# First hand-synchronised Bass kernel for the whole token tower: LoRA embedding lookup, layer norm with attention projection, and layer norm with an FP8-rounded FFN, software-pipelined over 64 token tiles

A Trainium2 kernel in raw Bass, reviewed for correctness before it was run.

## The reference

~~~python
import numpy as np
import jax
import jax.numpy as jnp
def _softmax(x, axis=-1):
    return jax.nn.softmax(x, axis=axis)
def _gelu(x):
    return jax.nn.gelu(x, approximate=True)
def _silu(x):
    return jax.nn.silu(x)
def _sigmoid(x):
    return jax.nn.sigmoid(x)
def _layernorm(x, axis=-1, eps=1e-05):
    m = jnp.mean(x, axis=axis, keepdims=True)
    v = jnp.var(x, axis=axis, keepdims=True)
    return (x - m) / jnp.sqrt(v + eps)
def _scatter_add(tgt, idx, src, axis=0):
    return tgt.at[idx].add(src)
def _segment_sum(src, seg, n):
    return jax.ops.segment_sum(src, seg, n)
kernel_name = 'mk_lm_tower_d1_tok_ids2048_r4_3f160b'
def setup_inputs(seed: int=0):
    np.random.seed(seed)
    _w = jnp.asarray
    def _rec_inputs():
        import jax
        import jax.numpy as jnp
        _rk = jax.random.key(seed)
        x = jax.random.randint(jax.random.fold_in(_rk, 1), (16, 512), 0, 31999, jnp.int32)
        return x
    x = _rec_inputs()
    def _L0_tok_setup():
        import jax, jax.numpy as jnp
        import numpy as np
        VOCAB = 8000
        D = 512
        RANK = 16
        ALPHA = 32
        SCALING = ALPHA / RANK
        BATCH, SEQ = (4, 1024)
        key = jax.random.key(seed)
        k1, k2, k3, k4 = jax.random.split(key, 4)
        x = jax.random.randint(k1, (BATCH, SEQ), 0, VOCAB, dtype=jnp.int64 if jax.config.jax_enable_x64 else jnp.int32)
        embed_weight = jax.random.normal(k2, (VOCAB, D), dtype=jnp.float32)
        lora_A = jax.random.normal(k3, (VOCAB, RANK), dtype=jnp.float32) * 0.01
        lora_B = jax.random.normal(k4, (RANK, D), dtype=jnp.float32)
        return {'x': x, 'embed_weight': embed_weight, 'lora_A': lora_A, 'lora_B': lora_B}
    _L0_tok_all = _L0_tok_setup()
    _L0_tok_in = {k: v for k, v in _L0_tok_all.items() if k in ('embed_weight', 'lora_A', 'lora_B')}
    del _L0_tok_all
    def _L0_attn_setup():
        import jax, jax.numpy as jnp
        import numpy as np
        ETA = 0.01
        ALPHA = 0.95
        THRESHOLD = 1.0
        B, S, IN, OUT = (4, 512, 512, 512)
        def _reference_tuple_inner(x, W, target_W, delta_W):
            y = jnp.einsum('bsi,oi->bso', x, W + delta_W)
            predicted = jnp.einsum('bsi,oi->bso', x, target_W)
            teach = y - predicted
            surprise = jnp.mean(jnp.linalg.norm(teach, axis=-1))
            denom = jnp.float32(B * S)
            delta = jnp.einsum('bso,bsi->oi', teach, x) / denom
            new_delta_W = jnp.where(surprise > THRESHOLD, ALPHA * delta_W + ETA * delta, delta_W)
            return (y, new_delta_W)
        key = jax.random.key(seed)
        k1, k2, k3, k4 = jax.random.split(key, 4)
        bound = 1.0 / np.sqrt(IN)
        x = jax.random.normal(k1, (B, S, IN), dtype=jnp.float32)
        W = jax.random.uniform(k2, (OUT, IN), jnp.float32, -bound, bound)
        target_W = jax.random.uniform(k3, (OUT, IN), jnp.float32, -bound, bound)
        delta_W = 0.01 * jax.random.normal(k4, (OUT, IN), dtype=jnp.float32)
        return {'x': x, 'W': W, 'target_W': target_W, 'delta_W': delta_W}
    _L0_attn_all = _L0_attn_setup()
    _L0_attn_in = {k: v for k, v in _L0_attn_all.items() if k in ('W', 'target_W', 'delta_W')}
    del _L0_attn_all
    def _L0_ffn_setup():
        import jax, jax.numpy as jnp
        import numpy as np
        BLOCK = 128
        MAXVAL = 448.0
        def _quant_dequant(x_flat):
            xb = x_flat.reshape(-1, BLOCK)
            s = jnp.max(jnp.abs(xb), axis=1, keepdims=True) / MAXVAL
            q = (xb / s).astype(jnp.float8_e4m3fn)
            return (q.astype(jnp.float32) * s).reshape(x_flat.shape)
        key = jax.random.key(seed)
        k1, k2 = jax.random.split(key)
        B, T, D, OUT = (4, 1024, 512, 512)
        x = jax.random.normal(k1, (B, T, D), dtype=jnp.float32)
        limit = float(np.sqrt(6.0 / (D + OUT)))
        weight = jax.random.uniform(k2, (OUT, D), minval=-limit, maxval=limit, dtype=jnp.float32)
        return {'x': x, 'weight': weight}
    _L0_ffn_all = _L0_ffn_setup()
    _L0_ffn_in = {k: v for k, v in _L0_ffn_all.items() if k in ('weight',)}
    del _L0_ffn_all
    return {'x': x, 'L0_tok_embed_weight': _L0_tok_in['embed_weight'], 'L0_tok_lora_A': _L0_tok_in['lora_A'], 'L0_tok_lora_B': _L0_tok_in['lora_B'], 'L0_attn_W': _L0_attn_in['W'], 'L0_attn_target_W': _L0_attn_in['target_W'], 'L0_attn_delta_W': _L0_attn_in['delta_W'], 'L0_ffn_weight': _L0_ffn_in['weight']}
def reference(x, L0_tok_embed_weight, L0_tok_lora_A, L0_tok_lora_B, L0_attn_W, L0_attn_target_W, L0_attn_delta_W, L0_ffn_weight):
    import jax
    import jax.numpy as jnp
    def _L0_tok_ref(x, embed_weight, lora_A, lora_B):
        import jax, jax.numpy as jnp
        import numpy as np
        VOCAB = 8000
        D = 512
        RANK = 16
        ALPHA = 32
        SCALING = ALPHA / RANK
        BATCH, SEQ = (4, 1024)
        base = embed_weight[x]
        lora = jnp.einsum('bsr,rd->bsd', lora_A[x], lora_B) * SCALING
        return base + lora
    def _L0_attn_ref(x, W, target_W, delta_W):
        import jax, jax.numpy as jnp
        import numpy as np
        ETA = 0.01
        ALPHA = 0.95
        THRESHOLD = 1.0
        B, S, IN, OUT = (4, 512, 512, 512)
        def _reference_tuple_inner(x, W, target_W, delta_W):
            y = jnp.einsum('bsi,oi->bso', x, W + delta_W)
            predicted = jnp.einsum('bsi,oi->bso', x, target_W)
            teach = y - predicted
            surprise = jnp.mean(jnp.linalg.norm(teach, axis=-1))
            denom = jnp.float32(B * S)
            delta = jnp.einsum('bso,bsi->oi', teach, x) / denom
            new_delta_W = jnp.where(surprise > THRESHOLD, ALPHA * delta_W + ETA * delta, delta_W)
            return (y, new_delta_W)
        return _reference_tuple_inner(x, W, target_W, delta_W)[0]
    def _L0_ffn_ref(x, weight):
        import jax, jax.numpy as jnp
        import numpy as np
        BLOCK = 128
        MAXVAL = 448.0
        def _quant_dequant(x_flat):
            xb = x_flat.reshape(-1, BLOCK)
            s = jnp.max(jnp.abs(xb), axis=1, keepdims=True) / MAXVAL
            q = (xb / s).astype(jnp.float8_e4m3fn)
            return (q.astype(jnp.float32) * s).reshape(x_flat.shape)
        B, T, D = x.shape
        x_deq = _quant_dequant(x.reshape(-1)).reshape(B * T, D)
        w_deq = _quant_dequant(weight.reshape(-1)).reshape(weight.shape)
        out = x_deq @ w_deq.T
        return out.reshape(B, T, -1)
    h = _L0_tok_ref(x, L0_tok_embed_weight, L0_tok_lora_A, L0_tok_lora_B)
    h = h + _L0_attn_ref(_layernorm(h, axis=-1), L0_attn_W, L0_attn_target_W, L0_attn_delta_W)
    h = h + _L0_ffn_ref(_layernorm(h, axis=-1), L0_ffn_weight)
    return h
_drawn_inputs = setup_inputs
def setup_inputs(seed=0):
    import zlib
    import numpy as np
    out = dict(_drawn_inputs(seed))
    spreads = {}
    factors = {}
    for name, (base, spread) in spreads.items():
        noise = np.random.default_rng([zlib.crc32(name.encode()), seed]).standard_normal(out[name].shape)
        drawn = base * np.exp(spread * noise) if base else spread * noise
        out[name] = jnp.asarray(drawn.astype(out[name].dtype))
    for name, factor in factors.items():
        out[name] = (out[name] * factor).astype(out[name].dtype)
    return out
~~~

## The kernel

A first version; none has passed the check yet.

The kernel runs the whole tower in one pipelined pass over 64 tiles of 128 tokens, with every engine working on neighbouring tiles and ordered by counted semaphores. The first layer norm's mean is folded into centred weights, and float32r products are made accurate by splitting operands into a high part and a remainder, the remainder of `h0` being formed in PSUM. FP8 rounding is reproduced in fp32 by adding and removing a raster value whose ulp equals the FP8 step. Embedding and LoRA rows are gathered ahead by indirect DMA, and weight preparation borrows the PSUM banks before the loop reaches them.

~~~python
from contextlib import ExitStack
import concourse.bass as bass
from concourse import mybir
P = 128
ALU = mybir.AluOpType
ACT = mybir.ActivationFunctionType
AX = mybir.AxisListType
F32 = mybir.dt.float32
F32R = mybir.dt.float32r
BF16 = mybir.dt.bfloat16
I32 = mybir.dt.int32
LORA_SCALING = 2.0
EPS = 1e-5
FP8_MAX = 448.0
FP8_BITS = 4
FP8_SUBNORMAL_STEP = 2.0**-9
LIFT = 2.0 ** (24 - FP8_BITS)
RASTER_FLOOR = 1.5 * 2.0**23 * FP8_SUBNORMAL_STEP
def token_tower(
    nc: bass.Bass,
    x: bass.AP,
    embed: bass.AP,
    lora_a: bass.AP,
    lora_b: bass.AP,
    attn_w: bass.AP,
    attn_delta: bass.AP,
    ffn_w: bass.AP,
    out: bass.AP,
):
    V, D = embed.shape
    R = lora_a.shape[1]
    KC = D // P
    x_flat = x.rearrange("b s -> (b s)")
    TILES = x_flat.shape[0] // P
    PAIRS = TILES // 2
    assert 8 * R == P
    x_dram = x_flat.rearrange("(p i) -> p i", i=TILES)
    out_dram = out.rearrange("b s d -> (b s) d").rearrange("(p i) d -> p i d", i=TILES)
    with ExitStack() as ctx:
        def sb(name, shape, dt=F32):
            return ctx.enter_context(nc.sbuf_tensor(name, shape, dt))
        def psum(name):
            return ctx.enter_context(nc.psum_tensor(name, [P, D], F32))
        def sem(name):
            return ctx.enter_context(nc.semaphore(name))
        ident = sb("ident", [P, P])
        neg_ident_r = sb("neg_ident_r", [P, P], F32R)
        ident_b = sb("ident_b", [P, P], BF16)
        neg_ident_b = sb("neg_ident_b", [P, P], BF16)
        minus_half = sb("minus_half", [P, 1])
        ones = sb("ones", [P, 2 * 2 * R])
        ids_raw = sb("ids_raw", [P, TILES], I32)
        ids_wrap = sb("ids_wrap", [P, TILES])
        ids_sum = sb("ids_sum", [P, TILES])
        ids = sb("ids", [P, TILES], I32)
        lora_b8 = sb("lora_b8", [P, D])
        lora_bh = sb("lora_bh", [P, D], F32R)
        lora_bs = sb("lora_bs", [P, D], F32R)
        wa_in = sb("wa_in", [P, KC, D])
        wd_in = sb("wd_in", [P, KC, D])
        wa_sum = sb("wa_sum", [P, KC])
        wf_in = sb("wf_in", [P, KC, D])
        wf_max = sb("wf_max", [P, KC * KC])
        wf_scale = sb("wf_scale", [P, KC * KC])
        wf_inv = sb("wf_inv", [P, KC * KC])
        wf_v = sb("wf_v", [P, KC, D])
        wf_abs = sb("wf_abs", [P, KC, D], BF16)
        wf_raster = sb("wf_raster", [P, KC, D], BF16)
        wf_t = sb("wf_t", [P, KC, D])
        wf_q = sb("wf_q", [P, KC, D])
        wf_deq = sb("wf_deq", [P, KC, D])
        wa_hi = sb("wa_hi", [P, KC, D], F32R)
        wa_lo = sb("wa_lo", [P, KC, D], F32R)
        wf_hi = sb("wf_hi", [P, KC, D], F32R)
        wf_lo = sb("wf_lo", [P, KC, D], F32R)
        ids_base = sb("ids_base", [P, 2], I32)
        ids_lora = sb("ids_lora", [P, 2], I32)
        base = [sb(f"base{u}", [P, D]) for u in range(2)]
        a_rows = sb("a_rows", [P, 2, R])
        a_split = sb("a_split", [P, 2, 4, R], F32R)
        a_t = sb("a_t", [P, P], F32R)
        h0 = [sb(f"h0_{u}", [P, D]) for u in range(2)]
        sum0 = [sb(f"sum0_{u}", [P, 1]) for u in range(2)]
        ssq0 = [sb(f"ssq0_{u}", [P, 1]) for u in range(2)]
        var0 = [sb(f"var0_{u}", [P, 1]) for u in range(2)]
        rstd0 = [sb(f"rstd0_{u}", [P, 1]) for u in range(2)]
        hi_t = [sb(f"hi_t{u}", [P, KC, P], F32R) for u in range(2)]
        lo_t = [sb(f"lo_t{u}", [P, KC, P], F32R) for u in range(2)]
        h1 = [sb(f"h1_{u}", [P, D]) for u in range(2)]
        sum1 = [sb(f"sum1_{u}", [P, 1]) for u in range(2)]
        cen = sb("cen", [P, D])
        ssq1 = [sb(f"ssq1_{u}", [P, 1]) for u in range(2)]
        var1 = [sb(f"var1_{u}", [P, 1]) for u in range(2)]
        rstd1 = [sb(f"rstd1_{u}", [P, 1]) for u in range(2)]
        bmax = [sb(f"bmax{u}", [P, KC]) for u in range(2)]
        binv = sb("binv", [P, KC])
        v = sb("v", [P, D])
        v_abs = sb("v_abs", [P, D], BF16)
        raster = sb("raster", [P, D], BF16)
        bscale = [sb(f"bscale{u}", [P, KC]) for u in range(2)]
        q_t = sb("q_t", [P, KC, P], F32R)
        part0 = sb("part0", [P, D])
        acc0 = sb("acc0", [P, D])
        outb = [sb(f"outb{u}", [P, D]) for u in range(2)]
        junk = sb("junk", [P, D], BF16)
        junk1 = sb("junk1", [P, D], BF16)
        lora_ps = psum("lora_ps")
        ht_ps = psum("ht_ps")
        y_ps = psum("y_ps")
        qt_ps = psum("qt_ps")
        ffn_ps = [psum(f"ffn_ps{b}") for b in range(KC)]
        banks = [lora_ps, ht_ps, y_ps, qt_ps, *ffn_ps]
        ids_landed, attn_landed, ffn_landed, lorab_landed = map(
            sem, ("ids_landed", "attn_landed", "ffn_landed", "lorab_landed"))
        zeroed, consts_ready, ids_step, ids_ready = map(
            sem, ("zeroed", "consts_ready", "ids_step", "ids_ready"))
        lorab_hi, lorab_ready = map(sem, ("lorab_hi", "lorab_ready"))
        wa_step, wa_centred, wf_step, wf_abs_ready, wf_deq_ready = map(
            sem, ("wa_step", "wa_centred", "wf_step", "wf_abs_ready", "wf_deq_ready"))
        w_turned, w_hi_ready, w_lo_ready = map(sem, ("w_turned", "w_hi_ready", "w_lo_ready"))
        base_landed = [sem(f"base_landed{u}") for u in range(2)]
        a_landed = sem("a_landed")
        ids_set, ids_lora_set = sem("ids_set"), sem("ids_lora_set")
        a_hi_ready, a_split_ready = sem("a_hi_ready"), sem("a_split_ready")
        at_turned, at_ready = sem("at_turned"), sem("at_ready")
        lora_ready, h0_ready, ssq0_ready, var0_ready, rstd0_ready = map(
            sem, ("lora_ready", "h0_ready", "ssq0_ready", "var0_ready", "rstd0_ready"))
        ht_ready, hi_ready, rest_ready, lo_ready, y_ready = map(
            sem, ("ht_ready", "hi_ready", "rest_ready", "lo_ready", "y_ready"))
        h1_ready, cen_ready, ssq1_ready, var1_ready, rstd1_ready = map(
            sem, ("h1_ready", "cen_ready", "ssq1_ready", "var1_ready", "rstd1_ready"))
        bmax_ready, binv_ready, v_ready, v_abs_ready, raster_ready, bscale_ready = map(
            sem, ("bmax_ready", "binv_ready", "v_ready", "v_abs_ready", "raster_ready", "bscale_ready"))
        qt_turned, qt_ready = sem("qt_turned"), sem("qt_ready")
        ffn_ready = [sem(f"ffn_ready{b}") for b in range(KC)]
        part0_ready, acc_ready = sem("part0_ready"), sem("acc_ready")
        added = [acc_ready] + [sem(f"added{b}") for b in range(1, KC)]
        out_ready = added[-1]
        stored = [sem(f"stored{u}") for u in range(2)]
        def tile(k, u, d=0):
            return k + (u + d) // 2, (u + d) % 2
        def exists(k, u):
            return not isinstance(k, int) or 0 <= 2 * k + u < TILES
        def wait(eng, s, value):
            if not isinstance(value, int) or value > 0:
                eng.wait_ge(s, value)
        FIRST, LAST = -4, TILES
        LOOP = (1, PAIRS - 2)
        def steps(eng, step, before=None):
            for i in range(FIRST, 2 * LOOP[0]):
                if before:
                    before(i)
                step(i // 2, i % 2)
            with eng.Fori(*LOOP) as k:
                step(k, 0)
                step(k, 1)
            for i in range(2 * LOOP[1], LAST + 1):
                step(i // 2, i % 2)
        block = ctx.enter_context(nc.Block())
        @block.sync
        def _(sp):
            sp.dma_start(ids_raw[:], x_dram).then_inc(ids_landed, 16)
            for g in range(P // R):
                sp.dma_start(lora_b8[g * R:(g + 1) * R, :], lora_b).then_inc(lorab_landed, 16)
            sp.dma_start(wa_in[:], attn_w.rearrange("(c p) k -> p c k", p=P)).then_inc(attn_landed, 16)
            sp.dma_start(wd_in[:], attn_delta.rearrange("(c p) k -> p c k", p=P)).then_inc(attn_landed, 16)
            sp.dma_start(wf_in[:], ffn_w.rearrange("(c p) k -> p c k", p=P)).then_inc(ffn_landed, 16)
            def step(k, u):
                k, u = tile(k, u, -1)
                if exists(k, u):
                    wait(sp, out_ready, 2 * k + u + 1)
                    sp.dma_start(out_dram[:, bass.ds(2 * k + u, 1), :], outb[u][:].unsqueeze(1))\
                      .then_inc(stored[u], 16)
            steps(sp, step)
            for u in range(2):
                sp.wait_ge(stored[u], 16 * PAIRS)
        @block.gpsimd
        def _(pool):
            n = 0
            for t, fill in ((ident, 1.0), (ident_b, 1.0), (neg_ident_b, -1.0)):
                n += 1
                pool.memset(t[:], 0.0).then_inc(zeroed, 1)
                pool.wait_ge(zeroed, n)
                pool.affine_select(out=t[:], in_=t[:], compare_op=ALU.not_equal, fill=fill, base=0,
                                   pattern=[[-1, P]], channel_multiplier=1).then_inc(consts_ready, 1)
            pool.memset(minus_half[:], -0.5).then_inc(consts_ready, 1)
            pool.memset(ones[:], 1.0).then_inc(consts_ready, 1)
            pool.wait_ge(consts_ready, 5)
            pool.wait_ge(ids_ready, 1)
            def step(k, u):
                kn, un = tile(k, u, 1)
                if exists(kn, un):
                    wait(pool, var0_ready, 2 * kn + un + 1)
                    wait(pool, h1_ready, 2 * kn + un - 1)
                    pool.tensor_tensor(rstd0[un][:], var0[un][:], minus_half[:], ALU.pow).then_inc(rstd0_ready, 1)
                kg, ug = tile(k, u, 3)
                if exists(kg, ug):
                    pool.tensor_copy(ids_base[:, ug:ug + 1], ids[:, bass.ds(2 * kg + ug, 1)]).then_inc(ids_set, 1)
                lora_pair = u == 0 and exists(k + 2, 0)
                if lora_pair:
                    pool.tensor_copy(ids_lora[:], ids[:, bass.ds(2 * k + 4, 2)]).then_inc(ids_lora_set, 1)
                kp, up = tile(k, u, -1)
                if exists(kg, ug):
                    wait(pool, ids_set, 2 * kg + ug + 1)
                if lora_pair:
                    wait(pool, ids_lora_set, k + 3)
                if exists(kp, up):
                    wait(pool, bscale_ready, 2 * kp + up - 1)
                    wait(pool, var1_ready, 2 * kp + up + 1)
                    pool.tensor_tensor(rstd1[up][:], var1[up][:], minus_half[:], ALU.pow).then_inc(rstd1_ready, 1)
                if exists(kg, ug):
                    pool.indirect_dma_start(base[ug][:], None, embed,
                                            bass.IndirectOffsetOnAxis(ap=ids_base[:, ug:ug + 1], axis=0))\
                        .then_inc(base_landed[ug], 16)
                if lora_pair:
                    for t in range(2):
                        pool.indirect_dma_start(a_rows[:, t, :], None, lora_a,
                                                bass.IndirectOffsetOnAxis(ap=ids_lora[:, t:t + 1], axis=0))\
                            .then_inc(a_landed, 16)
                if exists(kp, up):
                    wait(pool, part0_ready, 2 * kp + up + 1)
                    wait(pool, added[1], 2 * kp + up)
                    pool.tensor_tensor(acc0[:], h1[up][:], part0[:], ALU.add).then_inc(added[0], 1)
                q = k + 2
                if u == 1 and exists(q, 0):
                    wait(pool, a_landed, 32 * q + 32)
                    wait(pool, at_turned, q)
                    rows = a_rows[:].unsqueeze(2)
                    pool.tensor_tensor(a_split[:, :, 0:1, :], rows, ones4.unsqueeze(2), ALU.mult).then_inc(a_hi_ready, 1)
                    wait(pool, a_hi_ready, q + 1)
                    pool.tensor_tensor(a_split[:, :, 1:2, :], rows, a_split[:, :, 0:1, :].bitcast(F32),
                                       ALU.subtract)
                    pool.tensor_tensor(a_split[:, :, 3:4, :], rows, a_split[:, :, 0:1, :].bitcast(F32),
                                       ALU.subtract)
                    pool.tensor_tensor(a_split[:, :, 2:3, :], rows, ones4.unsqueeze(2), ALU.mult)\
                        .then_inc(a_split_ready, 1)
            ones4 = ones[:, 0:2 * R].rearrange("p (t r) -> p t r", t=2)
            steps(pool, step)
        @block.scalar
        def _(act):
            def hi_of_weight(n, hi, c):
                act.wait_ge(w_turned, n + 1)
                act.activation(hi[:, c, :], banks[n][:], ACT.Copy, scale=1.0 / D if n < KC else 1.0)\
                   .then_inc(w_hi_ready, 1)
            for c in range(KC):
                hi_of_weight(c, wa_hi, c)
            def step(k, u):
                kn, un = tile(k, u, 1)
                kp, up = tile(k, u, -1)
                if exists(kn, un):
                    t = 2 * kn + un
                    wait(act, y_ready, t - 1)
                    wait(act, ht_ready, t + 1)
                    act.activation(hi_t[un][:].rearrange("p c t -> p (c t)"), ht_ps[:], ACT.Copy)\
                       .then_inc(hi_ready, 1)
                if exists(kp, up):
                    t = 2 * kp + up
                    wait(act, raster_ready, t)
                    wait(act, v_ready, t + 1)
                    act.activation(v_abs[:], v[:], ACT.Abs, scale=LIFT).then_inc(v_abs_ready, 1)
                    wait(act, var1_ready, t - 1)
                    wait(act, cen_ready, t + 1)
                    act.activation(junk1[:], cen[:], ACT.Square, accum_out=ssq1[up][:]).then_inc(ssq1_ready, 1)
                if u == 0 and exists(k + 1, 0):
                    wait(act, lora_ready, 2 * (k + 1))
                    wait(act, at_turned, k + 2)
                    act.activation(a_t[:], lora_ps[:, 0:P], ACT.Copy).then_inc(at_ready, 1)
                if exists(kn, un):
                    t = 2 * kn + un
                    wait(act, var0_ready, t - 1)
                    wait(act, h0_ready, t + 1)
                    act.activation(junk[:], h0[un][:], ACT.Square, bias=sum0[un][:], scale=-float(D),
                                   accum_out=ssq0[un][:]).then_inc(ssq0_ready, 1)
                if exists(kp, up):
                    t = 2 * kp + up
                    wait(act, ffn_ready[KC - 1], t)
                    wait(act, qt_turned, t + 1)
                    act.activation(q_t[:].rearrange("p c t -> p (c t)"), qt_ps[:], ACT.Copy).then_inc(qt_ready, 1)
                if exists(kn, un):
                    t = 2 * kn + un
                    wait(act, rest_ready, t + 1)
                    act.activation(lo_t[un][:].rearrange("p c t -> p (c t)"), ht_ps[:], ACT.Copy)\
                       .then_inc(lo_ready, 1)
                if exists(kp, up):
                    t = 2 * kp + up
                    wait(act, added[0], t)
                    wait(act, bscale_ready, t + 1)
                    wait(act, ffn_ready[0], t + 1)
                    act.activation(part0[:], ffn_ps[0][:], ACT.Copy, scale=bscale[up][:, 0:1])\
                       .then_inc(part0_ready, 1)
            def before(i):
                if i == 0:
                    act.wait_ge(wf_step, 3)
                    act.activation(wf_abs[:], wf_v[:], ACT.Abs, scale=LIFT).then_inc(wf_abs_ready, 1)
                    for c in range(KC):
                        hi_of_weight(KC + c, wf_hi, c)
            steps(act, step, before)
        @block.tensor
        def _(pe):
            pe.wait_ge(consts_ready, 5)
            def turn_weight(ready, w, first):
                pe.wait_ge(ready, 1)
                for c in range(KC):
                    for o in range(KC):
                        last = pe.transpose(banks[first + c][:, o * P:(o + 1) * P], w[:, o, c * P:(c + 1) * P], ident[:])
                    last.then_inc(w_turned, 1)
            turn_weight(wa_centred, wa_in, 0)
            def step(k, u):
                kn, un = tile(k, u, 1)
                kp, up = tile(k, u, -1)
                kl, ul = tile(k, u, 2)
                if exists(kn, un):
                    t = 2 * kn + un
                    wait(pe, lo_ready, t)
                    wait(pe, h0_ready, t + 1)
                    for c in range(KC):
                        last = pe.matmul(ht_ps[:, c * P:(c + 1) * P], h0[un][:, c * P:(c + 1) * P], ident[:],
                                         is_transpose=True, start=(c == 0), stop=False, skip_group_check=True)
                    last.then_inc(ht_ready, 1)
                if u == 0 and exists(k + 1, 0):
                    wait(pe, h0_ready, 2 * (k + 1))
                    wait(pe, a_split_ready, k + 2)
                    pe.transpose(lora_ps[:, 0:P], a_split[:].bitcast(F32).rearrange("p t s r -> p (t s r)"), ident[:])\
                      .then_inc(at_turned, 1)
                if exists(k, u):
                    wait(pe, h1_ready, 2 * k + u)
                    wait(pe, hi_ready, 2 * k + u + 1)
                    for c in range(KC):
                        pe.matmul(y_ps[:], hi_t[u][:, c, :], wa_hi[:, c, :], start=(c == 0), stop=False)
                        pe.matmul(y_ps[:], hi_t[u][:, c, :], wa_lo[:, c, :], start=False, stop=False)
                if exists(kp, up):
                    t = 2 * kp + up
                    wait(pe, qt_ready, t)
                    wait(pe, v_ready, t + 1)
                    wait(pe, raster_ready, t + 1)
                    for c in range(KC):
                        cs = slice(c * P, (c + 1) * P)
                        pe.matmul(qt_ps[:, cs], raster[:, cs], neg_ident_b[:], start=True, stop=False)
                        pe.matmul(qt_ps[:, cs], v[:, cs], ident[:], is_transpose=True, start=False, stop=False)
                        last = pe.matmul(qt_ps[:, cs], raster[:, cs], ident_b[:], start=False, stop=True)
                    last.then_inc(qt_turned, 1)
                if exists(kn, un):
                    wait(pe, hi_ready, 2 * kn + un + 1)
                    pe.matmul(ht_ps[:], neg_ident_r[:], hi_t[un][:].rearrange("p c t -> p (c t)"),
                              start=False, stop=True, skip_group_check=True).then_inc(rest_ready, 1)
                if exists(k, u):
                    wait(pe, lo_ready, 2 * k + u + 1)
                    for c in range(KC):
                        last = pe.matmul(y_ps[:], lo_t[u][:, c, :], wa_hi[:, c, :], start=False, stop=(c == KC - 1))
                    last.then_inc(y_ready, 1)
                if exists(kl, ul):
                    wait(pe, h0_ready, 2 * kl + ul)
                    wait(pe, at_ready, kl + 1)
                    rows = slice(ul * 4 * R, (ul + 1) * 4 * R)
                    pe.matmul(lora_ps[:], a_t[rows, :], lora_bs[rows, :], start=True, stop=True)\
                      .then_inc(lora_ready, 1)
                if exists(kp, up):
                    t = 2 * kp + up
                    for b in range(KC):
                        if b == 0:
                            wait(pe, part0_ready, t)
                            wait(pe, qt_ready, t + 1)
                        else:
                            wait(pe, added[b], t)
                        pe.matmul(ffn_ps[b][:], q_t[:, b, :], wf_hi[:, b, :], start=True, stop=False)
                        pe.matmul(ffn_ps[b][:], q_t[:, b, :], wf_lo[:, b, :], start=False, stop=True)\
                          .then_inc(ffn_ready[b], 1)
            def before(i):
                if i == FIRST:
                    pe.wait_ge(w_lo_ready, KC)
                    pe.wait_ge(lorab_ready, 1)
                if i == 0:
                    turn_weight(wf_deq_ready, wf_deq, KC)
                if i == 1:
                    pe.wait_ge(w_lo_ready, 2 * KC)
            steps(pe, step, before)
        @block.vector
        def _(dve):
            dve.wait_ge(ids_landed, 16)
            dve.tensor_scalar(ids_wrap[:], ids_raw[:], 0.0, float(V), ALU.is_lt, ALU.mult).then_inc(ids_step, 1)
            dve.wait_ge(ids_step, 1)
            dve.tensor_tensor(ids_sum[:], ids_raw[:], ids_wrap[:], ALU.add).then_inc(ids_step, 1)
            dve.wait_ge(ids_step, 2)
            dve.tensor_scalar(ids[:], ids_sum[:], float(V - 1), 0.0, ALU.min, ALU.max).then_inc(ids_ready, 1)
            dve.wait_ge(lorab_landed, 16 * (P // R))
            dve.tensor_scalar(lora_bh[:], lora_b8[:], LORA_SCALING, None, ALU.mult).then_inc(lorab_hi, 1)
            dve.wait_ge(lorab_hi, 1)
            for g in range(4):
                rows = slice(32 * g, 32 * (g + 1))
                if g % 2 == 0:
                    last = dve.tensor_copy(lora_bs[rows, :], lora_bh[rows, :].bitcast(F32))
                else:
                    last = dve.scalar_tensor_tensor(out=lora_bs[rows, :], in0=lora_b8[rows, :], scalar=LORA_SCALING,
                                                    in1=lora_bh[rows, :].bitcast(F32), op0=ALU.mult,
                                                    op1=ALU.subtract)
            last.then_inc(lorab_ready, 1)
            dve.wait_ge(attn_landed, 32)
            dve.tensor_tensor(wd_in[:], wa_in[:], wd_in[:], ALU.add).then_inc(wa_step, 1)
            dve.wait_ge(wa_step, 1)
            dve.tensor_reduce(wa_sum[:], wd_in[:], AX.X, ALU.add).then_inc(wa_step, 1)
            dve.wait_ge(wa_step, 2)
            for c in range(KC):
                last = dve.tensor_scalar(wa_in[:, c, :], wd_in[:, c, :], float(D), wa_sum[:, c:c + 1],
                                         ALU.mult, ALU.subtract)
            last.then_inc(wa_centred, 1)
            def lo_of_weight(n, hi, lo, c):
                dve.wait_ge(w_hi_ready, n + 1)
                dve.scalar_tensor_tensor(out=lo[:, c, :], in0=banks[n][:], scalar=1.0 / D if n < KC else 1.0,
                                         in1=hi[:, c, :].bitcast(F32), op0=ALU.mult, op1=ALU.subtract)\
                   .then_inc(w_lo_ready, 1)
            for c in range(KC):
                lo_of_weight(c, wa_hi, wa_lo, c)
            def blocks(t):
                return t.rearrange("p c (b k) -> p (c b) k", k=P)
            def ffn_weight():
                done = 0
                def then(ins):
                    nonlocal done
                    done += 1
                    ins.then_inc(wf_step, 1)
                    dve.wait_ge(wf_step, done)
                def spread(t):
                    return t[:].unsqueeze(2).to_broadcast([P, KC * KC, P])
                dve.wait_ge(ffn_landed, 16)
                then(dve.tensor_reduce(wf_max[:], blocks(wf_in[:]), AX.X, ALU.max, apply_absolute_value=True))
                dve.tensor_scalar(wf_scale[:], wf_max[:], 1.0 / FP8_MAX, None, ALU.mult)
                then(dve.reciprocal(wf_inv[:], wf_max[:]))
                then(dve.scalar_tensor_tensor(out=blocks(wf_v[:]), in0=blocks(wf_in[:]), scalar=FP8_MAX,
                                              in1=spread(wf_inv), op0=ALU.mult, op1=ALU.mult))
                dve.wait_ge(wf_abs_ready, 1)
                then(dve.tensor_scalar(wf_raster[:], wf_abs[:], RASTER_FLOOR, None, ALU.max))
                then(dve.tensor_tensor(wf_t[:], wf_raster[:], wf_v[:], ALU.subtract))
                then(dve.tensor_tensor(wf_q[:], wf_raster[:], wf_t[:], ALU.subtract))
                dve.tensor_tensor(blocks(wf_deq[:]), blocks(wf_q[:]), spread(wf_scale), ALU.mult)\
                   .then_inc(wf_deq_ready, 1)
                for c in range(KC):
                    lo_of_weight(KC + c, wf_hi, wf_lo, c)
            def before(i):
                if i == 0:
                    ffn_weight()
            def step(k, u):
                kn, un = tile(k, u, 1)
                kp, up = tile(k, u, -1)
                kl, ul = tile(k, u, 2)
                if exists(kp, up):
                    t = 2 * kp + up
                    wait(dve, rstd1_ready, t - 1)
                    wait(dve, ssq1_ready, t + 1)
                    dve.tensor_scalar(var1[up][:], ssq1[up][:], float(D) ** -3, EPS, ALU.mult, ALU.add)\
                       .then_inc(var1_ready, 1)
                if exists(kn, un):
                    t = 2 * kn + un
                    wait(dve, rstd0_ready, t - 1)
                    wait(dve, ssq0_ready, t + 1)
                    dve.tensor_scalar(var0[un][:], ssq0[un][:], float(D) ** -3, EPS, ALU.mult, ALU.add)\
                       .then_inc(var0_ready, 1)
                if exists(k, u):
                    t = 2 * k + u
                    wait(dve, added[0], t - 1)
                    wait(dve, cen_ready, t - 1)
                    wait(dve, rstd0_ready, t + 1)
                    wait(dve, y_ready, t + 1)
                    dve.scalar_tensor_tensor(out=h1[u][:], in0=y_ps[:], scalar=rstd0[u][:], in1=h0[u][:],
                                             op0=ALU.mult, op1=ALU.add, accum_out=sum1[u][:]).then_inc(h1_ready, 1)
                if exists(kl, ul):
                    t = 2 * kl + ul
                    wait(dve, ht_ready, t - 1)
                    wait(dve, h1_ready, t - 1)
                    wait(dve, base_landed[ul], 16 * (kl + 1))
                    wait(dve, lora_ready, t + 1)
                    dve.scalar_tensor_tensor(out=h0[ul][:], in0=lora_ps[:], scalar=1.0, in1=base[ul][:],
                                             op0=ALU.mult, op1=ALU.add, accum_out=sum0[ul][:]).then_inc(h0_ready, 1)
                if exists(kp, up):
                    t = 2 * kp + up
                    wait(dve, added[KC - 1], t - 1)
                    wait(dve, rstd1_ready, t + 1)
                    dve.tensor_scalar(bscale[up][:], bmax[up][:], rstd1[up][:], 1.0 / (FP8_MAX * D),
                                      ALU.mult, ALU.mult).then_inc(bscale_ready, 1)
                if exists(k, u):
                    t = 2 * k + u
                    wait(dve, ssq1_ready, t)
                    wait(dve, v_ready, t)
                    wait(dve, h1_ready, t + 1)
                    dve.tensor_scalar(cen[:], h1[u][:], float(D), sum1[u][:], ALU.mult, ALU.subtract)\
                       .then_inc(cen_ready, 1)
                    wait(dve, bscale_ready, t - 1)
                    wait(dve, cen_ready, t + 1)
                    dve.tensor_reduce(bmax[u][:], cen[:].rearrange("p (b k) -> p b k", k=P), AX.X, ALU.max,
                                      apply_absolute_value=True).then_inc(bmax_ready, 1)
                    wait(dve, bmax_ready, t + 1)
                    dve.reciprocal(binv[:], bmax[u][:]).then_inc(binv_ready, 1)
                    wait(dve, qt_turned, t)
                    wait(dve, v_abs_ready, t)
                    wait(dve, binv_ready, t + 1)
                    dve.scalar_tensor_tensor(out=v[:].rearrange("p (b k) -> p b k", k=P),
                                             in0=cen[:].rearrange("p (b k) -> p b k", k=P), scalar=FP8_MAX,
                                             in1=binv[:].unsqueeze(2).to_broadcast([P, KC, P]),
                                             op0=ALU.mult, op1=ALU.mult).then_inc(v_ready, 1)
                def add_block(b):
                    t = 2 * kp + up
                    if b == 1:
                        wait(dve, stored[up], 16 * kp)
                    wait(dve, added[b - 1], t + 1)
                    wait(dve, ffn_ready[b], t + 1)
                    dve.scalar_tensor_tensor(out=outb[up][:], in0=ffn_ps[b][:], scalar=bscale[up][:, b:b + 1],
                                             in1=acc0[:] if b == 1 else outb[up][:], op0=ALU.mult, op1=ALU.add)\
                       .then_inc(added[b], 1)
                if exists(kp, up):
                    add_block(1)
                if exists(k, u):
                    t = 2 * k + u
                    wait(dve, v_abs_ready, t + 1)
                    dve.tensor_scalar(raster[:], v_abs[:], RASTER_FLOOR, None, ALU.max).then_inc(raster_ready, 1)
                if exists(kp, up):
                    for b in range(2, KC):
                        add_block(b)
            steps(dve, step, before)
_INS = ["x", "L0_tok_embed_weight", "L0_tok_lora_A", "L0_tok_lora_B", "L0_attn_W", "L0_attn_delta_W", "L0_ffn_weight"]
_OUT = "out"
def kernel(**inputs):
    import numpy as _np
    import concourse.bacc as _bacc
    from concourse import mybir as _mybir
    from concourse.bass_utils import run_bass_kernel_spmd as _run
    nc = _bacc.Bacc("TRN2", target_bir_lowering=False, num_devices=1)
    arrays, args = {}, []
    for name in _INS:
        a = _np.ascontiguousarray(inputs[name])
        arrays[f"in_{name}_dram"] = a
        args.append(nc.dram_tensor(f"in_{name}_dram", a.shape, _mybir.dt.from_np(a.dtype), kind="ExternalInput").ap())
    shape = (*inputs["x"].shape, inputs["L0_tok_embed_weight"].shape[1])
    out = nc.dram_tensor(_OUT, shape, _mybir.dt.float32, kind="ExternalOutput").ap()
    token_tower(nc, *args, out)
    r = _run(nc, [arrays], core_ids=[0])
    return r.results[0][_OUT]
~~~

## The check

The check is the build for the chip, then a run in the instruction-level simulator with its race detector on. The run must end, and the outputs must be finite and agree with the reference within bounds. The ways it can end:

A. it passes
B. a data race: two accesses to the same memory (SBUF, PSUM or DRAM) that nothing orders, a PSUM bank conflict among them
C. a semaphore race: a wait that different increments can meet, or an increment or clear that is not ordered with a wait and can change what the wait sees
D. deadlock or hang: instructions wait on each other for ever, whether the build finds the cycle, the simulator stops, or the run times out
E. NaN or inf turns up in an output or on the way
F. wrong values: finite, but they differ from the reference by more than the check allows
G. a read of memory that was never written or still holds another tile's data, or an access out of bounds
H. the build refuses the kernel: no space, an operand or instruction that the hardware rules do not allow, or a check of the builder such as low-precision accumulation
I. the chip stops the program with an error

## The review, before the run

Below, step i has n=i+1, c=i, p=i-1, l=i+2, g=i+3.

**Constants (least trusted).** PE relies on `pe.wait_ge(consts_ready, 5)`.
- The five increments come from three `affine_select`s over `((ident, 1.0), (ident_b, 1.0), (neg_ident_b, -1.0))` plus the memsets of `minus_half` and `ones`. The count is met.
- PE also reads a fourth matrix: `pe.matmul(ht_ps[:], neg_ident_r[:], hi_t[un]..., start=False, stop=True, ...)`.
- `neg_ident_r` appears only in its `sb(...)` declaration and in that matmul. No memset, copy, activation or DMA writes it, and it aliases no other tensor.
- The first read is at i=-1 (tile 0). The simulator holds NaN in those bytes, so `ht_ps` becomes NaN. `lo_t`, `y_ps`, `h1` and every output row follow.
- No wait can repair this, because there is no producer.

**Deadlock.** The closest loop is the DVE `raster` at step i, which waits `v_abs_ready` t+1. ACT produces that at step i+1, after `ht_ready` for tile i+2. That needs `h0` of tile i+2, which DVE wrote earlier in step i, and PE's step i, whose waits on DVE, `added[b]` among them, are for values from step i-1. No cycle. The weight phase at i==0 (`wf_step` 3, `wf_abs_ready`, `wf_deq_ready`, `w_turned`, `w_hi_ready`) is also acyclic.

**Trip counts.** The loop covers k=1..29 and reaches at most g=62 and lora pair 31. The tail covers 60..64. `stored[u]` ends at 16*32.

**PSUM.** Eight one-bank tensors fill PSUM.
- `ht_ps`: `lo_ready` t guards the refill, `hi_ready` guards the remainder matmul, and `rest_ready` guards the second read.
- `lora_ps`: `h0_ready`, `at_turned` and `at_ready` separate the transpose from the product.
- `y_ps`, `qt_ps`, `ffn_ps[b]`: guarded by `h1_ready`, `qt_ready`, and `part0_ready` or `added[b]`.
- Weight banks 0–3 are released by `w_lo_ready` 4 and banks 4–7 by `w_lo_ready` 8.
- ACT and DVE never read one weight bank together, because DVE waits `w_hi_ready` n+1.

**SBUF reuse.**
- `ids_base` and `base` for tile g: pool has already waited `var0_ready` for tile g-2, which follows that tile's gather and its `h0`.
- `a_rows`: later pool instructions are waited on before the next gather. `a_split` waits `at_turned` q.
- `h0`, `h1`, `cen`, `v`, `raster`, `bscale`, `part0`, `acc0`, `outb`: each has a wait covering its previous reader.
- Gather semaphores are waited at full totals (`32 * q + 32`, `16 * (kl + 1)`).

**Space.** SBUF use is about 140 KiB per partition, which fits.

**Layout.** The `a_split` slots hi, lo, hi, lo meet `lora_bs` quadrants hi, lo, hi, lo, with two 16-row copies per quadrant. All four partial products are formed, and scaling by 2 is included. Weight transposes give [k, out].

**Accumulation.** Only the first transpose into `ht_ps` has `start`, so the others overwrite cleared columns and the remainder matmul adds. The Trainium skill's PSUM page says 1- and 2-byte transposes never accumulate. The transposes here are fp32. The `qt_ps` sequence, which adds an fp32 transpose onto `-raster`, remains a smaller doubt.

**Numerics.** `LIFT` is 2^20, so the raster ulp is 2^(e-3), which is the FP8 normal step. The floor 1.5*2^14 has ulp 2^-9, which is the subnormal step. Binade edges and ties come out right. The variance factor D^-3 matches squares of D-scaled deviations. Ids wrap and clamp as the reference's indexing does.

**Build.** Dtype pairings look regular, and accumulators are fp32. A float32r producer check could object to the unwritten operand, which leaves a little for H.

The fault is a read of never-written SBUF. The report could instead name the NaN it produces.

Chances: A 1%, B 3%, C 1%, D 2%, E 27%, F 3%, G 55%, H 7%, I 1%.

Forecast: G

## The result

The version read memory that it had not written, or went out of bounds.

~~~text
RuntimeError: Attempt to read data for sbuf tensor neg_ident_r (id: 7) accessed memory that's uninitialized
~~~

## The repair

A later version passed the same check. Against the failing version:

~~~diff
--- before.py
+++ after.py
@@ -112,8 +112,8 @@
         banks = [lora_ps, ht_ps, y_ps, qt_ps, *ffn_ps]
         ids_landed, attn_landed, ffn_landed, lorab_landed = map(
             sem, ("ids_landed", "attn_landed", "ffn_landed", "lorab_landed"))
-        zeroed, consts_ready, ids_step, ids_ready = map(
-            sem, ("zeroed", "consts_ready", "ids_step", "ids_ready"))
+        zeroed, neg_ready, consts_ready, ids_step, ids_ready = map(
+            sem, ("zeroed", "neg_ready", "consts_ready", "ids_step", "ids_ready"))
         lorab_hi, lorab_ready = map(sem, ("lorab_hi", "lorab_ready"))
         wa_step, wa_centred, wf_step, wf_abs_ready, wf_deq_ready = map(
             sem, ("wa_step", "wa_centred", "wf_step", "wf_abs_ready", "wf_deq_ready"))
@@ -181,6 +181,10 @@
                 n += 1
                 pool.memset(t[:], 0.0).then_inc(zeroed, 1)
                 pool.wait_ge(zeroed, n)
+                if t is ident:
+                    pool.affine_select(out=neg_ident_r[:], in_=ident[:], compare_op=ALU.not_equal, fill=-1.0, base=0,
+                                       pattern=[[-1, P]], channel_multiplier=1).then_inc(neg_ready, 1)
+                    pool.wait_ge(neg_ready, 1)
                 pool.affine_select(out=t[:], in_=t[:], compare_op=ALU.not_equal, fill=fill, base=0,
                                    pattern=[[-1, P]], channel_multiplier=1).then_inc(consts_ready, 1)
             pool.memset(minus_half[:], -0.5).then_inc(consts_ready, 1)
~~~

## Which parts matter

Each of these was run through the same check:

- only the part of the repair at lines 115 to 116 (from `zeroed, consts_ready, ids_step, ids_ready = map(`) of the failing version: read memory that it had not written, or went out of bounds, as before

## Why

The fault is a missing producer. `neg_ident_r` is declared by `neg_ident_r = sb("neg_ident_r", [P, P], F32R)` and read in one place, PE's `pe.matmul(ht_ps[:], neg_ident_r[:], hi_t[un][:].rearrange("p c t -> p (c t)"),` with `start=False, stop=True`. No other line names it.

The Pool engine's constant loop runs over `((ident, 1.0), (ident_b, 1.0), (neg_ident_b, -1.0))`. It fills the bf16 negative identity but not the float32r one.

The semaphores do not expose the gap. PE's `pe.wait_ge(consts_ready, 5)` is met by three `affine_select`s and the memsets of `minus_half` and `ones`. Five is also exactly the number of increments, so the count looks right while a sixth constant is missing.

The matmul is guarded by `exists(kn, un)` with `tile(k, u, 1)`. Counting from `FIRST = -4`, i=-2 gives k=-1, u=0 and tile index -1, which is skipped. i=-1 gives k=-1, u=1 and tile 0. So i=-1 issues the first read, once `hi_ready` reaches 1. The message names the tensor, "sbuf tensor neg_ident_r (id: 7)", and not the instruction. This matmul is the tensor's only reader.

In the repair, the curing line is the added `affine_select(out=neg_ident_r[:], in_=ident[:], ... fill=-1.0, ...)`. It runs while `ident` still holds the zeros of its memset. Off-diagonal elements therefore stay 0 and the diagonal becomes -1, which is the matrix that subtracts `hi_t` from the transposed `h0` in `ht_ps`. This is a cure and not a silencing: the value written is the one the product needs, and the later version agreed with the reference.

The pair `.then_inc(neg_ready, 1)` and `pool.wait_ge(neg_ready, 1)` does one job, and the place of the added `affine_select` does another.
- The pair makes the new read of `ident` finish before the next `affine_select` rewrites `ident` in place.
- The place puts the write of `neg_ident_r` ahead of every `consts_ready` increment, each of which is on a later Pool compute instruction. PE's unchanged wait for 5 then also covers the new tensor.

The change at the `map(sem, ...)` lines only declares `neg_ready`. It was run alone and failed as before, so it cures nothing by itself. The second part needs that name and was not run alone.

The runs leave some points open. Nothing shows what happens if the `affine_select` is added without its semaphore (not run). Nothing shows whether a direct memset of the float32r tensor would have been accepted (not run). The failing run stopped at this read, but the later version passed with only these lines changed, so no second fault of the failing text needed repair for this check.

## On a chip

By the code it would do harm on a chip, unless the bytes left there happened to be the negated identity: no instruction writes `neg_ident_r`, so the matmul multiplies `hi_t` by whatever bytes lie in that SBUF range and adds the result to `ht_ps`. Even if those bytes were all zero, `lo_t` would hold the whole transposed `h0` instead of the remainder, and the attention product would come out at roughly twice its value. Nothing shown says what SBUF holds at the start, so the size and form of the error in a given run are open.

## The review in hindsight

The review found the cause and chose the right letter. The deciding step was to list what the five `consts_ready` increments stand for and compare that with the matrices PE reads, instead of stopping at "The count is met." It then stated that `neg_ident_r` "appears only in its `sb(...)` declaration and in that matmul", which a search for the name confirms. It also placed the first read at i=-1, which the trip arithmetic bears out.

One passage went further than the run: "so `ht_ps` becomes NaN. `lo_t`, `y_ps`, `h1` and every output row follow." The tool refused the read itself, so that chain was never reached. This is also why 27% on E was generous once a read of never-written memory had been established.

The small doubt about "A float32r producer check" did not come true: the reported error is the uninitialised read.

## What to carry to other kernels

For every on-chip tensor in a hand-synchronised kernel, find the line that writes it before studying what orders the accesses. A wait whose count matches its increments does not show that every tensor the waiter reads was written, so list which writes each increment stands for, with those ordered before it, and compare the list with what the waiter reads. Look hardest at families of similar constants, such as the same matrix in two dtypes or signs, where a setup loop can fill all but one. When a late constant is built from another's intermediate state, order that read before the in-place rewrite, as the repair does with `neg_ready`.
